# Pacing the Pool queue's gathers of source rows against the PE's progress through the counted groups

A Trainium2 kernel in raw Bass, reviewed for correctness before it was run.

## The reference

~~~python
import numpy as np
import jax
import jax.numpy as jnp
def _softmax(x, axis=-1):
    return jax.nn.softmax(x, axis=axis)
def _gelu(x):
    return jax.nn.gelu(x, approximate=True)
def _silu(x):
    return jax.nn.silu(x)
def _sigmoid(x):
    return jax.nn.sigmoid(x)
def _layernorm(x, axis=-1, eps=1e-05):
    m = jnp.mean(x, axis=axis, keepdims=True)
    v = jnp.var(x, axis=axis, keepdims=True)
    return (x - m) / jnp.sqrt(v + eps)
def _scatter_add(tgt, idx, src, axis=0):
    return tgt.at[idx].add(src)
def _segment_sum(src, seg, n):
    return jax.ops.segment_sum(src, seg, n)
kernel_name = 'mk_gnn_resnorm_d1_gnn_r8_f7e9a5'
def setup_inputs(seed: int=0):
    np.random.seed(seed)
    _w = jnp.asarray
    def _rec_inputs():
        import jax
        import jax.numpy as jnp
        _gk = jax.random.key(seed)
        x = -0.000202 + 1 * jax.random.normal(jax.random.fold_in(_gk, 1), (12500, 64), jnp.float32)
        src = jax.random.randint(jax.random.fold_in(_gk, 2), (400000,), 0, 12500, jnp.int32)
        dst = jax.random.randint(jax.random.fold_in(_gk, 3), (400000,), 0, 12500, jnp.int32)
        _o = jnp.argsort(dst, stable=True)
        src = src[_o]
        dst = dst[_o]
        edge_attr_64 = -8.16379e-05 + 0.999858 * jax.random.normal(jax.random.fold_in(_gk, 12), (400000, 64), jnp.float32)
        edge_weight1 = jax.random.uniform(jax.random.fold_in(_gk, 13), (400000, 1), jnp.float32, 0.0, 0.999999)
        return (x, src, dst, edge_attr_64, edge_weight1)
    x, src, dst, edge_attr_64, edge_weight1 = _rec_inputs()
    def _L0_gnn_setup():
        import jax, jax.numpy as jnp
        import numpy as np
        N_SRC = 12500
        N_DST = 12500
        N_EDGES = 200000
        HID = 64
        key = jax.random.key(seed)
        ks = jax.random.split(key, 7)
        feat_src = jax.random.normal(ks[0], (N_SRC, HID), dtype=jnp.float32)
        review_feat = jax.random.normal(ks[1], (N_EDGES, HID), dtype=jnp.float32)
        edge_w = jax.random.uniform(ks[2], (N_EDGES, 1), dtype=jnp.float32)
        bound = float(np.sqrt(6.0 / (HID + HID)))
        node_w = jax.random.uniform(ks[3], (HID, HID), dtype=jnp.float32, minval=-bound, maxval=bound)
        review_w = jax.random.uniform(ks[4], (HID, HID), dtype=jnp.float32, minval=-bound, maxval=bound)
        src_idx = jax.random.randint(ks[5], (N_EDGES,), 0, N_SRC, dtype=jnp.int32)
        dst_idx = jax.random.randint(ks[6], (N_EDGES,), 0, N_DST, dtype=jnp.int32)
        return {'feat_src': feat_src, 'review_feat': review_feat, 'edge_w': edge_w, 'node_w': node_w, 'review_w': review_w, 'src_idx': src_idx, 'dst_idx': dst_idx}
    _L0_gnn_all = _L0_gnn_setup()
    _L0_gnn_in = {k: v for k, v in _L0_gnn_all.items() if k in ('node_w', 'review_w')}
    del _L0_gnn_all
    return {'x': x, 'src': src, 'dst': dst, 'edge_attr_64': edge_attr_64, 'edge_weight1': edge_weight1, 'L0_gnn_node_w': _L0_gnn_in['node_w'], 'L0_gnn_review_w': _L0_gnn_in['review_w']}
def reference(x, src, dst, edge_attr_64, edge_weight1, L0_gnn_node_w, L0_gnn_review_w):
    import jax
    import jax.numpy as jnp
    def _L0_gnn_ref(feat_src, review_feat, edge_w, node_w, review_w, src_idx, dst_idx):
        import jax, jax.numpy as jnp
        import numpy as np
        N_SRC = 12500
        N_DST = 12500
        N_EDGES = 200000
        HID = 64
        h = feat_src @ node_w.T
        rf = review_feat @ review_w.T
        m = (h[src_idx] + rf) * edge_w
        return jax.ops.segment_sum(m, dst_idx, num_segments=N_DST)
    x = _layernorm(x + _L0_gnn_ref(x, edge_attr_64, edge_weight1, L0_gnn_node_w, L0_gnn_review_w, src, dst), axis=-1)
    return x
_drawn_inputs = setup_inputs
def setup_inputs(seed=0):
    import zlib
    import numpy as np
    out = dict(_drawn_inputs(seed))
    spreads = {}
    factors = {}
    for name, (base, spread) in spreads.items():
        noise = np.random.default_rng([zlib.crc32(name.encode()), seed]).standard_normal(out[name].shape)
        drawn = base * np.exp(spread * noise) if base else spread * noise
        out[name] = jnp.asarray(drawn.astype(out[name].dtype))
    for name, factor in factors.items():
        out[name] = (out[name] * factor).astype(out[name].dtype)
    return out
~~~

## The kernel before

This version passed the check below.

Parts that the change does not touch are left out, as marked.

~~~python
from collections import namedtuple
from contextlib import ExitStack
import concourse.bass as bass
from concourse import mybir
ALU = mybir.AluOpType
ACT = mybir.ActivationFunctionType
F32 = mybir.dt.float32
F16 = mybir.dt.float16
BF16 = mybir.dt.bfloat16
I32 = mybir.dt.int32
U32 = mybir.dt.uint32
AX_X = mybir.AxisListType.X
P = 128
LO_BITS = 7
TILES = 25
CHUNK_SLOTS = 2
PARTS = 5
PART_BUFS = 3
WIN = 128
WIN_SHIFT = 7
GT = 18
HOT_BUFS = 3
SPAN = 7
UT = 16
SLOTS = 4
BATCH = 4
CYCLE = 16
UNITS = 116
STEPS = (2, 1, 2, 1, 2, 2, 1, 2, 1, 2)
LATE_UNITS = 4
PAD = 32
BEGUN = 2
FAR = -1000.0
LN_EPS = 1e-5
def build(nc, x, src, dst, attr, weight, node_w, review_w, out):
    NODES, F = x.shape
    EDGES = src.shape[0]
    CHUNK = P * TILES
    ALL_CHUNKS = EDGES // CHUNK
    GROUP = GT * P
    UNIT = UT * P
    COUNTED_FROM = UNITS * UNIT
    COUNTED = (EDGES - COUNTED_FROM) // P
    GROUPS = (COUNTED - 1) // GT + 1
    GT0 = COUNTED - (GROUPS - 1) * GT
    PER_PART = TILES // PARTS
    NS = GT * SPAN
    HI = (NODES - 1) // P + 1
    HALF = HI * SPAN // 2
    ROUND_GROUPS = len(STEPS)
    ROUNDS = (GROUPS - 1) // ROUND_GROUPS - 1
    BT = BATCH * UT
    BATCHES = UNITS // BATCH
    QUADS = P // PAD
    BLOCKS_U = UT // QUADS
    assert EDGES == ALL_CHUNKS * CHUNK and 2 * F == P
    assert sum(STEPS) == CYCLE and CYCLE == 4 * BATCH and SLOTS == BATCH and UNITS % BATCH == 0
    assert GROUPS - 1 == (ROUNDS + 1) * ROUND_GROUPS and UNITS == (ROUNDS + 1) * CYCLE + LATE_UNITS
    assert GT0 >= HOT_BUFS and GT % HOT_BUFS == 0 and UNITS <= P and GROUPS <= P
    assert TILES == PARTS * PER_PART and WIN == 1 << WIN_SHIFT and P == 1 << LO_BITS
    assert HI % 2 == 0 and HALF <= 512 and HI * SPAN <= 2048 and NS <= P and ALL_CHUNKS <= P
    MAX_WINDOWS = (NODES - 1) // WIN + 1
    ALL_WINDOWS = MAX_WINDOWS * ALL_CHUNKS
    late_rows = range(((UNITS - LATE_UNITS) * UNIT * NODES // EDGES - WIN) // P,
                      (UNITS * UNIT * NODES // EDGES + 2 * WIN) // P + 1)
    LATE_NODES = (late_rows[0] * P, (late_rows[-1] + 1) * P)
    J = 8
    middle = late_rows[len(late_rows) // 2]
    edges = sorted({*range(0, late_rows[0], J), late_rows[0], middle, *range(late_rows[-1] + 1, HI, J), HI})
    blocks = [(h, until - h) for h, until in zip(edges, edges[1:])]
    BLOCKS = len(blocks)
    late = [b for b, (h, _) in enumerate(blocks) if h in late_rows]
    early = [b for b in range(BLOCKS) if b not in late]
    ACT_BLOCKS = len(early) // 2 + 1
    assert late_rows[-1] + 1 < NODES // P and late_rows[0] > 0
    BY_P = NODES // P
    G_DST_DMAS = 1 + (GT - 1) // GT0 + 1
    with ExitStack() as ctx:
        def sb(name, shape, dt=F32):
            return ctx.enter_context(nc.sbuf_tensor(name, shape, dt))
        def ps(name, shape, dt=F32):
            return ctx.enter_context(nc.psum_tensor(name, shape, dt))
        def sem(name):
            return ctx.enter_context(nc.semaphore(name))
        sums = sb("sums", [P, NODES + WIN])
        rows = sb("rows", [P, SLOTS, UT, 2 * F])
        stage = [sb(f"stage{b}", [BT, 2, P], I32) for b in range(2)]
        stage_w = [sb(f"stage_w{b}", [BT, P]) for b in range(2)]
        unit_src = sb("unit_src", [BT, P])
        unit_rel = sb("unit_rel", [BT, P])
        unit_first = sb("unit_first", [BT, 1])
        first_at = sb("first_at", [BT, 2, BATCH * BLOCKS_U])
        first_mask = sb("first_mask", [BT, 2, BATCH * BLOCKS_U])
        quad_of = sb("quad_of", [BT, P])
        all_ones = sb("all_ones", [BT, P])
        part_i = sb("part_i", [P, 2], I32)
        part_f = sb("part_f", [P, 3])
        src_cols = sb("src_cols", [P, BATCH, BT], I32)
        rel_cols = sb("rel_cols", [P, BATCH, 2, BT])
        slot_dst = sb("slot_dst", [P, BATCH, BATCH * BLOCKS_U])
        unit_hot = [sb(f"unit_hot{b}", [P, UT, PAD]) for b in range(2)]
        slot_hot = [sb(f"slot_hot{b}", [P, BLOCKS_U, WIN]) for b in range(2)]
        unit_slots = [sb(f"unit_slots{b}", [P, BLOCKS_U * 2 * F]) for b in range(2)]
# ... lines 104 to 128 left out
        eps = sb("eps", [P, 1])
        group_tab = sb("group_tab", [1, GROUPS], I32)
        unit_tab = sb("unit_tab", [1, UNITS], I32)
        flag_tab = sb("flag_tab", [1, 2], I32)
        room = counts[:, :, :].rearrange("p h n -> p (h n)")
        def part(at, np_, shape, dt=F32):
# ... lines 135 to 137 left out
            flat = room[0:np_, at:at + size]
            flat = flat.bitcast(dt) if dt != F32 else flat
            return at + size, flat.rearrange("p (a b) -> p a b", a=shape[0])
        at, g_dst = part(0, GROUPS, [GT, P], I32)
        at, g_lo_hi = part(at, GROUPS, [2, GT])
        at, g_wide = part(at, GROUPS, [2, GT])
        at, g_bad = part(at, GROUPS, [1, 8])
        at, u_dst = part(at, UNITS, [UT, P], I32)
        at, u_lo_hi = part(at, UNITS, [2, UT])
        at, u_wide = part(at, UNITS, [2, UT])
        at, u_bad = part(at, UNITS, [1, 8])
        at, u_last = part(at, UNITS, [1, 1])
        at, slot_far = part(at, NS, [2, GT])
        at, bad_row = part(at, 1, [1, GROUPS + UNITS])
        at, u_rows = part(at, 1, [2, UNITS])
        at, g_worst = part(at, 1, [1, 2])
# ... lines 154 to 190 left out
        batch_ps = attr_ps[:, P:P + 3 * BT]
        first_ps = attr_ps[:, P + 3 * BT:P + 3 * BT + BATCH * BLOCKS_U]
        window_ps = unit_ps
        REL_COL = (W0 + 1) * GT
# ... lines 195 to 213 left out
        attr_landed = [sem(f"attr_landed{s}") for s in range(SLOTS)]
        gathers_begun = sem("gathers_begun")
        gathered = [sem(f"gathered{s}") for s in range(SLOTS)]
        unit_hot_made = sem("unit_hot_made")
# ... lines 218 to 235 left out
        g_rows_landed = sem("g_rows_landed")
        g_attr_landed = sem("g_attr_landed")
        prepared = sem("prepared")
        prep_step = sem("prep_step")
        turned = sem("turned")
        cols_ready = sem("cols_ready")
        hot_rel_ready = sem("hot_rel_ready")
        hot_ready = sem("hot_ready")
        counted = sem("counted")
        counts_read = sem("counts_read")
        attr_read = sem("attr_read")
        x_summed = sem("x_summed")
        x_read = sem("x_read")
        slots_turned = sem("slots_turned")
        slots_read = sem("slots_read")
        slots_hot = sem("slots_hot")
        slots_multiplied = sem("slots_multiplied")
        sums_ready = sem("sums_ready")
        out_multiplied = sem("out_multiplied")
        out_added = sem("out_added")
        totals_ready = sem("totals_ready")
        centred = sem("centred")
        squared = sem("squared")
        var_ready = sem("var_ready")
        std_ready = sem("std_ready")
        rstd_ready = sem("rstd_ready")
        act_scaled = sem("act_scaled")
        pool_scaled = sem("pool_scaled")
        stored = sem("stored")
        block = ctx.enter_context(nc.Block())
        def by_partition(dram, c):
            return dram[bass.ds(c * CHUNK, CHUNK)].rearrange("(p k) -> p k", k=TILES)
        def tiles_of(g):
            return GT0 if isinstance(g, int) and g == 0 else GT
        def edges_of(g):
            if isinstance(g, int) and g == 0:
                return bass.ds(COUNTED_FROM, GT0 * P)
            return bass.ds(COUNTED_FROM + GT0 * P + (g - 1) * GROUP, GROUP)
        def tiles_before(g):
            return 0 if isinstance(g, int) and g == 0 else (g - 1) * GT + GT0
        weights = weight.rearrange("e a -> (e a)")
        def is_narrow(eng):
            return eng.value_load(flag_tab[0:1, 0:1], min_val=0, max_val=1)
        def is_calm(eng):
            return eng.value_load(flag_tab[0:1, 1:2], min_val=0, max_val=1)
        Unit = namedtuple("Unit", "u i b")
        Batch = namedtuple("Batch", "q buf stage k")
        Step = namedtuple("Step", "g units batch added")
        def unit_at(r, i):
            return Unit(r * CYCLE + i, i % CYCLE, r * BATCH + i // BATCH)
        def batch_at(r, c):
            return Batch(r * BATCH + c, c % BATCH, c % 2, r * (BATCH // 2) + c // 2)
        def round_steps(r):
            i, adds = 0, r * (CYCLE + ROUND_GROUPS) + 1
            for n, size in enumerate(STEPS):
                units = [unit_at(r, k) for k in range(i, i + size)]
                begun = [k // BATCH for k in range(i, i + size) if k % BATCH == 0]
                batch = batch_at(r, begun[0] + 2) if begun else None
                if isinstance(r, int) and batch and batch.q >= BATCHES:
                    batch = None
                yield Step(r * ROUND_GROUPS + n + 1, units, batch, adds)
                i += size
                adds += size + 1
        last_units = [unit_at(ROUNDS + 1, i) for i in range(LATE_UNITS)]
        last_adds = (ROUNDS + 1) * (CYCLE + ROUND_GROUPS) + 1
        def each_unit(eng, do):
            with eng.Fori(0, ROUNDS + 1) as r:
                for i in range(CYCLE):
                    do(unit_at(r, i))
            for unit in last_units:
                do(unit)
        def at_chunk_slot(c):
            return c, c % CHUNK_SLOTS, c // CHUNK_SLOTS
        def each_chunk(eng, do):
            with eng.Fori(0, ALL_CHUNKS // CHUNK_SLOTS) as r:
                for s in range(CHUNK_SLOTS):
                    do(r * CHUNK_SLOTS + s, s, r)
            assert ALL_CHUNKS % CHUNK_SLOTS == 1
            return do(*at_chunk_slot(ALL_CHUNKS - 1))
        @block.sync
        def _(sp):
            def load_batch(batch):
                if not isinstance(batch.q, int) or batch.q >= 2:
                    sp.wait_ge(batch_turned, batch.q - 1)
                edges = bass.ds(batch.q * (BT * P), BT * P)
                for n, dram in enumerate((src, dst)):
                    sp.dma_start(stage[batch.stage][:, n, :], dram[edges].rearrange("(t e) -> t e", e=P)
                                 ).then_inc(batch_landed[batch.stage], 16)
                sp.dma_start(stage_w[batch.stage][:, :], weights[edges].rearrange("(t e) -> t e", e=P)
                             ).then_inc(batch_landed[batch.stage], 16)
            def load_attr(unit):
                s = unit.i % SLOTS
                if not isinstance(unit.u, int) or unit.u >= SLOTS:
                    sp.wait_ge(unit_summed, unit.u - SLOTS + 1 + BEGUN)
                sp.dma_start(rows[:, s, :, F:2 * F],
                             attr[bass.ds(unit.u * UNIT, UNIT), :].rearrange("(t e) f -> e t f", e=P)
                             ).then_inc(attr_landed[s], 16)
            def load_unit(unit):
                if unit.i % BATCH == 0:
                    c = unit.i // BATCH
                    batch = Batch(unit.b + 1, (c + 1) % BATCH, (c + 1) % 2, None)
                    if not isinstance(unit.b, int) or 2 <= batch.q < BATCHES:
                        load_batch(batch)
                load_attr(unit)
# ... lines 340 to 345 left out
                             attr[bass.ds(c * CHUNK, CHUNK), :].rearrange("(p k) f -> p k f", k=TILES)
                             ).then_inc(edge_landed[s], 16)
            for c in range(2):
                load_batch(batch_at(0, c))
            sp.dma_start(u_dst, dst[0:COUNTED_FROM].rearrange("(u t e) -> u t e", t=UT, e=P)).then_inc(u_dst_loaded, 16)
            sp.dma_start(g_dst[1:GROUPS, :, :], dst[COUNTED_FROM + GT0 * P:EDGES].rearrange(
                "(g t e) -> g t e", t=GT, e=P)).then_inc(g_dst_loaded, 16)
            for t0 in range(0, GT, GT0):
                n = min(GT0, GT - t0)
                sp.dma_start(g_dst[0:1, t0:t0 + n, :], dst[COUNTED_FROM:COUNTED_FROM + n * P].rearrange(
                    "(a t e) -> a t e", a=1, e=P)).then_inc(g_dst_loaded, 16)
            sp.dma_start(w_both[:, 0:F], node_w).then_inc(w_loaded, 16)
            sp.dma_start(w_both[:, F:2 * F], review_w).then_inc(w_loaded, 16)
            for i in range(SLOTS):
                load_attr(unit_at(0, i))
            sp.wait_ge(tables_ready, 1)
            with sp.If(is_narrow(sp) == 1):
                for i in range(SLOTS, CYCLE):
                    load_unit(unit_at(0, i))
                with sp.Fori(1, ROUNDS + 1) as r:
                    for i in range(CYCLE):
                        load_unit(unit_at(r, i))
                for unit in last_units:
                    load_unit(unit)
            with sp.Else():
                for s in range(SLOTS):
                    sp.wait_ge(attr_landed[s], 16)
                    sp.wait_ge(gathered[s], 16 * UT)
                sp.dma_start(dst_i[:, 0, :], dst.rearrange("(c e) -> c e", e=CHUNK)).then_inc(chunk_dst_loaded, 16)
                each_chunk(sp, load_chunk)
            for n, b in enumerate(early + late):
                h0, j = blocks[b]
                if n < ACT_BLOCKS:
                    sp.wait_ge(act_scaled, n + 1)
                else:
                    sp.wait_ge(pool_scaled, n - ACT_BLOCKS + 1)
                whole = min(j, BY_P - h0)
                if whole:
                    sp.dma_start(out[h0 * P:(h0 + whole) * P, :].rearrange("(h l) f -> l h f", l=P),
                                 x_tab[:, h0:h0 + whole, :]).then_inc(stored, 16)
                if whole < j:
                    sp.dma_start(out[BY_P * P:NODES, :], x_tab[0:NODES - BY_P * P, BY_P, :]).then_inc(stored, 16)
            sp.wait_ge(stored, 16 * (sum(h0 < BY_P for h0, _ in blocks) + (BY_P < HI)))
        @block.gpsimd
        def _(pool):
            def gather_unit(unit):
                s, c = unit.i % SLOTS, unit.i // BATCH
                pool.wait_ge(src_ready, unit.b + 1)
                if not isinstance(unit.u, int) or unit.u >= SLOTS:
                    pool.wait_ge(unit_summed, unit.u - SLOTS + 1 + BEGUN)
                pool.sem_inc(gathers_begun, 1)
                for t in range(UT):
                    k = unit.i % BATCH * UT + t
                    pool.indirect_dma_start(
                        out=rows[:, s, t, 0:F], out_offset=None, in_=x,
                        in_offset=bass.IndirectOffsetOnAxis(ap=src_cols[:, c, k:k + 1].bitcast(U32), axis=0),
                    ).then_inc(gathered[s], 16)
            def gather_chunk(c, s, r):
                pool.wait_ge(src_landed[s], (r + 1) * 16)
                pool.wait_ge(slot_free[s], r + 1)
                pool.sem_inc(gathers_begun, 1)
                for k in range(TILES):
                    pool.indirect_dma_start(
                        out=chunk_rows[:, s, k, 0:F], out_offset=None, in_=x,
                        in_offset=bass.IndirectOffsetOnAxis(ap=src_sb[:, s, k:k + 1].bitcast(U32), axis=0),
                    ).then_inc(chunk_gathered[s][k // PER_PART], 16)
            pool.memset(ident[:, :], 0.0).then_inc(masks_made, 1)
            pool.memset(first_mask[:, 0, :], 1.0).then_inc(masks_made, 1)
            pool.memset(first_mask[:, 1, :], 0.0).then_inc(masks_made, 1)
            pool.iota(quad_of[:, :], pattern=[[1, QUADS], [0, PAD]], base=0, channel_multiplier=0,
                      allow_small_or_imprecise_dtypes=True).then_inc(masks_made, 1)
            pool.iota(part_i[:, 0:1], pattern=[[0, 1]], base=0, channel_multiplier=1).then_inc(masks_made, 1)
            pool.iota(column[:, :], pattern=[[1, WIN]], base=0, channel_multiplier=0,
                      allow_small_or_imprecise_dtypes=True).then_inc(masks_made, 1)
            pool.wait_ge(masks_made, 6)
            pool.affine_select(out=ident[:, :], in_=ident[:, :], compare_op=ALU.not_equal, fill=1.0,
                               base=0, pattern=[[-1, P]], channel_multiplier=1).then_inc(masks_made, 1)
            pool.affine_select(out=first_mask[:, 0, :], in_=first_mask[:, 0, :], compare_op=ALU.is_ge, fill=0.0,
                               base=0, pattern=[[-QUADS, BATCH * BLOCKS_U]], channel_multiplier=1
                               ).then_inc(masks_made, 1)
            pool.affine_select(out=first_mask[:, 1, :].rearrange("p (u b) -> p u b", u=BATCH),
                               in_=first_mask[:, 1, :].rearrange("p (u b) -> p u b", u=BATCH),
                               compare_op=ALU.not_equal, fill=-1.0,
                               base=0, pattern=[[-UT, BATCH], [0, BLOCKS_U]], channel_multiplier=1
                               ).then_inc(masks_made, 1)
            pool.wait_ge(masks_made, 9)
            pool.affine_select(out=first_mask[:, 0, :], in_=first_mask[:, 0, :], compare_op=ALU.is_ge, fill=0.0,
                               base=QUADS - 1, pattern=[[QUADS, BATCH * BLOCKS_U]], channel_multiplier=-1
                               ).then_inc(masks_made, 1)
            pool.memset(spread[:, :], 1.0).then_inc(pool_made, 1)
            pool.memset(fold[:, :], 0.0).then_inc(pool_made, 1)
            pool.iota(count16[:, :], pattern=[[1, HI * SPAN]], base=0, channel_multiplier=0,
                      allow_small_or_imprecise_dtypes=True).then_inc(pool_made, 1)
            pool.iota(slot_far[:, 0, :], pattern=[[-SPAN, GT]], base=0, channel_multiplier=1,
                      allow_small_or_imprecise_dtypes=True).then_inc(pool_made, 1)
            pool.wait_ge(pool_made, 4)
            pool.affine_select(out=fold[:, :], in_=fold[:, :], compare_op=ALU.not_equal, fill=1.0,
                               base=0, pattern=[[-1, F]], channel_multiplier=1).then_inc(pool_made, 1)
# ... lines 444 to 453 left out
            with pool.If(is_narrow(pool) == 1):
                for i in range(SLOTS, CYCLE):
                    gather_unit(unit_at(0, i))
                with pool.Fori(1, ROUNDS + 1) as r:
                    for i in range(CYCLE):
                        gather_unit(unit_at(r, i))
                for unit in last_units:
                    gather_unit(unit)
            with pool.Else():
                for s in range(SLOTS):
                    pool.wait_ge(attr_landed[s], 16)
                    pool.wait_ge(gathered[s], 16 * UT)
                each_chunk(pool, gather_chunk)
            for n, b in enumerate((early + late)[ACT_BLOCKS:]):
# ... lines 468 to 473 left out
        def _(dve):
# ... lines 475 to 480 left out
            def prepare_batch(batch):
                dve.wait_ge(batch_landed[batch.stage], (batch.k + 1) * 48)
                if not isinstance(batch.q, int) or batch.q >= 1:
                    dve.wait_ge(batch_turned, batch.q)
                src_i, dst_i = stage[batch.stage][:, 0, :], stage[batch.stage][:, 1, :]
# ... lines 486 to 494 left out
            def make_unit_hot(unit):
                h, k = unit.i % 2, unit.i % BATCH * UT
                dve.wait_ge(batch_read, unit.b + 1)
                dve.wait_ge(unit_summed, unit.u - 1 + BEGUN)
                hot = unit_hot[h][:, :, 0:SPAN]
                rel, w = (rel_cols[:, unit.i // BATCH, n, k:k + UT].unsqueeze(2).to_broadcast([P, UT, SPAN])
                          for n in range(2))
                dve.tensor_tensor(hot, column[:, 0:SPAN].unsqueeze(1).to_broadcast([P, UT, SPAN]), rel, ALU.is_equal
                                  ).then_inc(unit_hot_made, 1)
                dve.wait_ge(unit_hot_made, unit.u * 2 + 1)
                dve.tensor_tensor(hot, hot, w, ALU.mult).then_inc(unit_hot_made, 1)
            def make_slot_hot(unit):
                k = unit.i % BATCH * BLOCKS_U
                dve.wait_ge(batch_read, unit.b + 1)
                dve.wait_ge(unit_multiplied, unit.u - 1 + BEGUN)
                dve.tensor_tensor(slot_hot[unit.i % 2][:, :, :],
                                  column[:, :].unsqueeze(1).to_broadcast([P, BLOCKS_U, WIN]),
                                  slot_dst[:, unit.i // BATCH, k:k + BLOCKS_U].unsqueeze(2).to_broadcast(
                                      [P, BLOCKS_U, WIN]), ALU.is_equal).then_inc(slot_hot_made, 1)
            def copy_unit(unit):
# ... lines 515 to 522 left out
            def add_chunk(c, s, r, first=None):
# ... lines 524 to 531 left out
                with dve.Fori(first, until) as w:
# ... lines 533 to 546 left out
                    to = nc.s_assert_within(
                        base + (w - first) * WIN, 0, NODES - 1, skip_runtime_bounds_check_because=
                        "a chunk's last window begins at or before its largest dst, which is a node")
                    dve.tensor_tensor(sums[:, bass.ds(to, WIN)], sums[:, bass.ds(to, WIN)],
                                      window_ps[:, 0:WIN], ALU.add).then_inc(window_added, 1)
                dve.sem_inc(slot_free[s], 1)
                return until
            def make_chunk_tables():
                dve.wait_ge(chunk_dst_loaded, 16)
# ... lines 556 to 571 left out
                for s in range(CHUNK_SLOTS):
                    dve.sem_inc(slot_free[s], 1)
                dve.sem_inc(window_added, 1)
                dve.sem_inc(left_ready, 1)
                dve.sem_inc(chunk_tables, 1)
            def prepare(g):
                nt = tiles_of(g)
                dve.wait_ge(g_rows_landed, (g + 1) * 48)
                if not (isinstance(g, int) and g == 0):
                    dve.wait_ge(turned, g)
                src_i, dst_i, w_i = g_idx[0:nt, 0, :], g_idx[0:nt, 1, :], g_w[0:nt, :]
                cut, pack, parts = w_cut[0:nt, :, :], packed[0:nt, :, :], hi_lo[0:nt, :, :]
# ... lines 584 to 598 left out
            def make_hot(g, tiles):
                n0 = tiles_before(g)
                for t in tiles:
                    h = t % HOT_BUFS
                    if t >= HOT_BUFS:
                        dve.wait_ge(counted, n0 + t - HOT_BUFS + 1)
                    dve.tensor_scalar(hot_key[h][:, :], count16[:, :], cols[:, KEY, t:t + 1], None, ALU.is_equal)
                    made = dve.scalar_tensor_tensor(
# ... lines 607 to 609 left out
            def begin_hot(g):
                dve.wait_ge(cols_ready, g + 1)
                n0, nt = tiles_before(g), tiles_of(g)
                if not (isinstance(g, int) and g == 0):
                    dve.wait_ge(counted, n0)
                rel = hot_rel[:, 0:nt, :]
                dve.tensor_tensor(rel, column[:, 0:SPAN].unsqueeze(1).to_broadcast([P, nt, SPAN]),
# ... lines 617 to 632 left out
            def total_nodes():
                dve.wait_ge(x_tab_loaded, 32 if NODES % P else 16)
                for h0, j in blocks:
                    made = dve.tensor_reduce(x_total[:, h0:h0 + j], x_tab[:, h0:h0 + j, :], AX_X, ALU.add)
# ... lines 637 to 663 left out
            def sums_are_ready(adds):
                dve.wait_ge(added, adds)
                dve.sem_inc(sums_ready, 1)
            dve.wait_ge(masks_made, 6)
            step(dve.tensor_scalar(part_i[:, 1:2], part_i[:, 0:1], QUADS - 1, None, ALU.bitwise_and))
# ... lines 669 to 721 left out
            dve.wait_ge(rows_turned, 1)
            at_ = GROUPS + UNITS
            dve.tensor_copy(bad_row[:, 0, :], row_ps[0:1, 0:at_])
            dve.tensor_copy(group_tab[:, :], row_ps[0:1, at_:at_ + GROUPS])
            dve.tensor_copy(u_rows, row_ps[0:1, at_ + GROUPS:at_ + GROUPS + 2 * UNITS].rearrange(
                "p (a u) -> p a u", a=2))
            step(dve.tensor_copy(unit_tab[:, :], row_ps[0:1, at_ + GROUPS:at_ + GROUPS + UNITS]))
            dst_of_late = u_rows[:, :, UNITS - LATE_UNITS:UNITS]
            dve.tensor_scalar(calm[:, 0, :], dst_of_late[:, 0, :], float(LATE_NODES[0]), None, ALU.is_ge)
# ... lines 731 to 745 left out
            with dve.If(narrow == 1):
# ... lines 747 to 753 left out
                def step_of(at, ahead):
# ... lines 755 to 772 left out
                    make_slots_hot(g)
                    if not (isinstance(g, int) and g == GROUPS - 1):
                        prepare(g + 1)
                        if at.batch:
# ... lines 777 to 785 left out
                total_nodes()
                add_slots(GROUPS - 1, last_adds)
                make_slot_hot(last_units[0])
                make_unit_hot(last_units[1])
                make_slot_hot(last_units[1])
                dve.wait_ge(x_summed, GROUPS)
                calm_now = is_calm(dve)
                with dve.If(calm_now == 1):
# ... lines 794 to 805 left out
                with dve.If(calm_now == 0):
                    dve.sem_inc(sums_ready, 1)
                    finish(early, 0)
            with dve.Else():
# ... lines 810 to 812 left out
                dve.wait_ge(window_added, until + 1)
                dve.sem_inc(sums_ready, 2)
                finish(early, 0)
            finish(late, len(early))
        @block.scalar
        def _(act):
# ... lines 819 to 834 left out
            def read_cols(g):
                act.wait_ge(turned, g + 1)
                if not isinstance(g, int) or g >= 1:
                    act.wait_ge(slots_hot, g)
                nt = tiles_of(g)
# ... lines 840 to 846 left out
            def read_counts(g, tiles):
                n0 = tiles_before(g)
                for t in tiles:
                    act.wait_ge(counted, n0 + t + 1)
                    if t == 0 and not (isinstance(g, int) and g == 0):
                        act.wait_ge(x_summed, g)
                    act.activation(
                        counts[:, :, t * SPAN:(t + 1) * SPAN].rearrange("p (a h) d -> p a h d", a=2),
# ... lines 855 to 864 left out
            def read_x_sums(g):
                act.wait_ge(x_summed, g + 1)
                ns = tiles_of(g) * SPAN
                act.activation(x_sums[:, 0:ns], x_sums_ps[:, 0:ns], ACT.Copy).then_inc(x_read, 1)
            act.sem_inc(unit_copied, BEGUN)
            load_rows(0)
            load_attr(0)
# ... lines 872 to 881 left out
            with act.If(is_narrow(act) == 1):
# ... lines 883 to 890 left out
                def step_of(at):
# ... lines 892 to 898 left out
                    read_attr(g)
                    if not (isinstance(g, int) and g == GROUPS - 1):
                        load_attr(g + 1)
                        if at.batch:
                            read_batch(at.batch)
                        read_cols(g + 1)
                        if not (isinstance(g, int) and g == GROUPS - 2):
                            load_rows(g + 2)
                    read_x_sums(g)
# ... lines 908 to 910 left out
                for at in round_steps(ROUNDS):
                    step_of(at)
                read_slots(GROUPS - 1)
            def square_and_root(n):
                h0, j = blocks[(early + late)[n]]
# ... lines 916 to 933 left out
        def _(pe):
            def turn_batch(batch):
                pe.wait_ge(batch_prepared, batch.q + 1)
                if not isinstance(batch.q, int) or batch.q >= 1:
                    pe.wait_ge(batch_read, batch.q)
                    pe.wait_ge(src_ready, batch.q)
# ... lines 940 to 944 left out
            def sum_unit(unit):
                s, h = unit.i % SLOTS, unit.i % 2
                pe.wait_ge(unit_hot_made, unit.u * 2 + 2)
                pe.wait_ge(attr_landed[s], (unit.b + 1) * 16)
                pe.wait_ge(gathered[s], (unit.b + 1) * (16 * UT))
                pe.wait_ge(unit_copied, unit.u + BEGUN)
                for b in range(BLOCKS_U):
# ... lines 952 to 964 left out
            def sum_chunk(c, s, r, first=None):
# ... lines 966 to 968 left out
                with pe.Fori(first, until) as w:
                    pe.wait_ge(edge_landed[s], (r + 1) * 48)
                    pe.wait_ge(window_added, w + 1)
                    for k in range(TILES):
# ... lines 973 to 976 left out
                        done = pe.matmul(window_ps[:, 0:WIN], chunk_rows[:, s, k, :],
                                         scatter[:, q % PART_BUFS, i * WIN:(i + 1) * WIN],
                                         start=(k == 0), stop=(k == TILES - 1))
                        if i == PER_PART - 1 and q < PARTS - PART_BUFS:
                            done.then_inc(part_used[q], 1)
                    done.then_inc(window_summed, 1)
                return until
            def turn_cols(g):
                pe.wait_ge(prepared, g + 1)
                if not isinstance(g, int) or g >= 1:
                    pe.wait_ge(cols_ready, g)
                nt = tiles_of(g)
                pe.matmul(turn_ps[0:nt * SPAN, REL_COL:REL_COL + 1], spread[0:nt, 0:nt * SPAN], tile_first[0:nt, 0:1],
                          start=True, stop=True)
                for q in range(W0):
                    pe.transpose(turn_ps[:, q * GT:q * GT + nt], packed[0:nt, q, :], ident[0:nt, 0:nt])
                pe.transpose(turn_ps[:, W0 * GT:W0 * GT + nt], g_w[0:nt, :], ident[0:nt, 0:nt]).then_inc(turned, 1)
            def count_tiles(g, tiles):
                n0 = tiles_before(g)
                for t in tiles:
                    h, b = t % HOT_BUFS, t % 2
                    pe.wait_ge(hot_ready, n0 + t + 1)
                    if t % 2 == 0:
                        until = min(t + 2, tiles_of(g))
                        pe.matmul(attr_ps[0:(until - t) * F, t * SPAN:until * SPAN],
                                  g_attr[:, t:until, :].rearrange("p t f -> p (t f)"),
                                  hot_rel[:, t:until, :].rearrange("p t d -> p (t d)"), start=True, stop=True)
                    if not (isinstance(g, int) and n0 + t < 2):
                        pe.wait_ge(counts_read, n0 + t - 1)
                    for i in range(3):
                        for a in range(2):
                            last = pe.matmul(count_ps[b][:, a, 0:HALF], hot_lo[h][:, i, :],
                                             hot_key[h][:, a * HALF:(a + 1) * HALF], start=(i == 0), stop=(i == 2))
                    last.then_inc(counted, 1)
            def wait_attr(g):
                pe.wait_ge(g_attr_landed, (g + 1) * 16)
                if not isinstance(g, int) or g >= 1:
                    pe.wait_ge(attr_read, g)
            def sum_x(g, batch=None):
                ns = tiles_of(g) * SPAN
                pe.wait_ge(counts_read, tiles_before(g) + tiles_of(g))
                if not isinstance(g, int) or g >= 1:
                    pe.wait_ge(slots_read, g)
                for hi in range(HI):
                    if hi == HI // 2:
                        if batch:
                            pe.wait_ge(attr_read, g + 1)
                            turn_batch(batch)
                        if not (isinstance(g, int) and g == GROUPS - 1):
                            turn_cols(g + 1)
                    half = hi % 2
                    done = pe.matmul(x_sums_ps[half * F:(half + 1) * F, 0:ns], x_tab[:, hi, :], counts[:, hi, 0:ns],
                                     start=(hi < 2), stop=(hi >= HI - 2))
                done.then_inc(x_summed, 1)
            def turn_slots(g):
                pe.wait_ge(x_read, g + 1)
# ... lines 1033 to 1042 left out
            def multiply_out(which, before, ready):
                pe.wait_ge(sums_ready, ready)
                for n, b in enumerate(which, before):
# ... lines 1046 to 1051 left out
                    last.then_inc(out_multiplied, 1)
            pe.sem_inc(unit_summed, BEGUN)
            pe.sem_inc(unit_multiplied, BEGUN)
            pe.wait_ge(masks_made, 10)
            turn_batch(batch_at(0, 0))
# ... lines 1057 to 1059 left out
            at_ = 0
            for col, n in ((g_bad[:, 0, 7:8], GROUPS), (u_bad[:, 0, 7:8], UNITS), (g_lo_hi[:, 0, 0:1], GROUPS),
                           (u_lo_hi[:, 0, 0:1], UNITS), (u_last[:, 0, :], UNITS)):
                turned_row = pe.matmul(row_ps[0:1, at_:at_ + n], col, ident[0:n, 0:n], start=True, stop=True)
# ... lines 1064 to 1069 left out
            with pe.If(is_narrow(pe) == 1):
# ... lines 1071 to 1073 left out
                count_tiles(0, range(GT0))
                pe.wait_ge(x_tab_loaded, 32 if NODES % P else 16)
                sum_x(0)
                def step_of(at, turned_batch):
# ... lines 1078 to 1111 left out
            with pe.Else():
                pe.wait_ge(x_tab_loaded, 32 if NODES % P else 16)
                pe.wait_ge(g_attr_landed, 16)
                pe.wait_ge(chunk_cols, 1)
# ... lines 1116 to 1124 left out
INPUTS = ["x", "src", "dst", "edge_attr_64", "edge_weight1", "L0_gnn_node_w", "L0_gnn_review_w"]
def kernel(**inputs):
# ... lines 1127 to 1131 left out
    for name in INPUTS:
        a = np.ascontiguousarray(inputs[name])
        arrays[name] = a
        args.append(nc.dram_tensor(name, a.shape, mybir.dt.from_np(a.dtype), kind="ExternalInput").ap())
    out = nc.dram_tensor("out", arrays["x"].shape, F32, kind="ExternalOutput").ap()
# ... lines 1137 to 1140 left out
~~~

## The change

The indirect gathers for a unit used to be issued in one burst as soon as the row slot was free. The change splits each unit's sixteen gathers into four quarters. Each quarter waits until the PE has reached the matching point of its schedule, two units ahead of use: a finished `sum_x`, a counted tile, or the turning of the next group's columns. This spreads gather traffic evenly beside the other DMA loads.

~~~diff
--- before.py
+++ after.py
@@ -27,8 +27,12 @@
 CYCLE = 16
 UNITS = 116
 STEPS = (2, 1, 2, 1, 2, 2, 1, 2, 1, 2)
 LATE_UNITS = 4
+QUARTERS = 4
+LEAD = 8
+AT_FIRST = 0.09
+AT_TILE = 0.034
 PAD = 32
 BEGUN = 2
 FAR = -1000.0
 LN_EPS = 1e-5
@@ -277,13 +281,13 @@
         def is_narrow(eng):
             return eng.value_load(flag_tab[0:1, 0:1], min_val=0, max_val=1)
         def is_calm(eng):
             return eng.value_load(flag_tab[0:1, 1:2], min_val=0, max_val=1)
-        Unit = namedtuple("Unit", "u i b")
+        Unit = namedtuple("Unit", "u i b r")
         Batch = namedtuple("Batch", "q buf stage k")
         Step = namedtuple("Step", "g units batch added")
         def unit_at(r, i):
-            return Unit(r * CYCLE + i, i % CYCLE, r * BATCH + i // BATCH)
+            return Unit(r * CYCLE + i, i % CYCLE, r * BATCH + i // BATCH, r)
         def batch_at(r, c):
             return Batch(r * BATCH + c, c % BATCH, c % 2, r * (BATCH // 2) + c // 2)
         def round_steps(r):
             i, adds = 0, r * (CYCLE + ROUND_GROUPS) + 1
@@ -387,15 +391,29 @@
                     sp.dma_start(out[BY_P * P:NODES, :], x_tab[0:NODES - BY_P * P, BY_P, :]).then_inc(stored, 16)
             sp.wait_ge(stored, 16 * (sum(h0 < BY_P for h0, _ in blocks) + (BY_P < HI)))
         @block.gpsimd
         def _(pool):
+            def wait_progress(unit, quarter):
+                steps_ahead, at = divmod(((unit.i * QUARTERS + quarter - LEAD) * ROUND_GROUPS) / (CYCLE * QUARTERS), 1)
+                g = unit.r * ROUND_GROUPS + int(steps_ahead) + 1
+                if isinstance(g, int) and (g < 1 or g >= GROUPS):
+                    return
+                t = int((at - AT_FIRST) / AT_TILE)
+                if at < AT_FIRST:
+                    pool.wait_ge(x_summed, g)
+                elif t < GT:
+                    pool.wait_ge(counted, tiles_before(g) + t + 1)
+                else:
+                    pool.wait_ge(turned, g + 2)
             def gather_unit(unit):
                 s, c = unit.i % SLOTS, unit.i // BATCH
                 pool.wait_ge(src_ready, unit.b + 1)
                 if not isinstance(unit.u, int) or unit.u >= SLOTS:
                     pool.wait_ge(unit_summed, unit.u - SLOTS + 1 + BEGUN)
-                pool.sem_inc(gathers_begun, 1)
                 for t in range(UT):
+                    if t % (UT // QUARTERS) == 0:
+                        wait_progress(unit, t // (UT // QUARTERS))
+                        pool.sem_inc(gathers_begun, 1)
                     k = unit.i % BATCH * UT + t
                     pool.indirect_dma_start(
                         out=rows[:, s, t, 0:F], out_offset=None, in_=x,
                         in_offset=bass.IndirectOffsetOnAxis(ap=src_cols[:, c, k:k + 1].bitcast(U32), axis=0),
~~~

## The check

The check is the build for the chip, then a run in the instruction-level simulator with its race detector on. The run must end, and the outputs must be finite and agree with the reference within bounds. The ways it can end:

A. it passes
B. a data race: two accesses to the same memory (SBUF, PSUM or DRAM) that nothing orders, a PSUM bank conflict among them
C. a semaphore race: a wait that different increments can meet, or an increment or clear that is not ordered with a wait and can change what the wait sees
D. deadlock or hang: instructions wait on each other for ever, whether the build finds the cycle, the simulator stops, or the run times out
E. NaN or inf turns up in an output or on the way
F. wrong values: finite, but they differ from the reference by more than the check allows
G. a read of memory that was never written or still holds another tile's data, or an access out of bounds
H. the build refuses the kernel: no space, an operand or instruction that the hardware rules do not allow, or a check of the builder such as low-precision accumulation
I. the chip stops the program with an error

## The review, before the run

**Row slots and index columns.** From unit 4 on, `rows[:, s, t, 0:F]` is still written only after `pool.wait_ge(unit_summed, unit.u - SLOTS + 1 + BEGUN)`. It is read only after `pe.wait_ge(gathered[s], (unit.b + 1) * (16 * UT))`. Each unit still gives 16 increments of 16. `src_cols` is still guarded by `src_ready`. The new waits only delay gathers, so no ordering edge is lost.

**`gathers_begun`.** It now rises four times per unit. No wait on it appears in the shown code. A hidden wait used as a throttle would only pass earlier.

**Semaphore kind.** In the code shown, `x_summed`, `counted` and `turned` are incremented only by PE instructions in program order. Pool is one more waiter, and no clears are added.

**Types and shapes.** `Unit` gains a field and is built only in `unit_at`. `unit.i` and `quarter` are Python integers. Only `g` may be a runtime expression, as in other waits.

**Lead inside the rounds.** Quarter 3 of unit `i` sits at 0.625·(i − 1.25) steps. Against the cumulative `STEPS` starts 0, 2, 3, 5, 6, 8, 10, 11, 13, 14, this always falls in a step before the one that sums the unit. Examples: unit 3 waits in step 1 and is used in step 2; unit 9 waits in step 4 and is used in step 5. No cycle is visible there, although the body of PE's `step_of` is hidden.

**Prologue.** The `Else` branch's waits on `gathered[s]` imply that units 0 to 3 are gathered before the branch. Units 0 and 1 give `g < 1` and return. Unit 2 quarter 0 waits for `x_summed >= 1`, which PE produces only in its narrow branch. A wide input would hang here. The test data is sorted with about 32 edges per node, so 128 edges span about five nodes against `SPAN = 7`, and the narrow branch is expected.

**The tail, which deserves the least trust.** Numbers:
- `COUNTED = (400000 - 116*2048)/128 = 1269`, so `GROUPS = 71`, `GT0 = 9` and `ROUNDS = 6`.
- `last_units` have `r = 7` and `i = 0..3`.

`turned` rises once per `turn_cols`. One call must be the opening `turn_cols(0)` in the hidden prologue. The rest come from `sum_x(g)` under `if not (isinstance(g, int) and g == GROUPS - 1)`, for g = 0 to 69. The final value is 71. DVE's `prepare(g + 1)` has the same exclusion, so there is no group 71 to turn.

Waits of the last units:
- i=0, quarters 0 and 1: positions −1.25 and −1.094, `g = 69`, t = 19 and 24, `turned >= 71`. Reachable.
- i=0, quarter 2: `g = 70`, `at = 0.0625`, `x_summed >= 70`. Reachable.
- i=0 quarter 3 and i=1 quarters 0 to 2: tiles 3, 8, 12 and 17 of group 70. The largest is `counted >= 9 + 69*18 + 18 = 1269`, exactly the total. Reachable.
- i=1, quarter 3: (4+3−8)·10/64 = −0.15625, so `divmod` gives (−1, 0.84375) and `g = 70 - 1 + 1 = 70`. The test `g >= GROUPS` is false because 70 < 71. `t = int(0.75375/0.034) = 22`, not below `GT`, so the code takes `pool.wait_ge(turned, g + 2)`, that is `turned >= 72`.
- i=2 and i=3: `g >= 71`, so they return.

`turned` never reaches 72. Pool stops before the last four gathers of unit 113. `gathered[1]` stays short, so `sum_unit` for that unit waits on PE for ever. The later units and the output wait behind it. The guard excludes groups beyond the last one, but the third kind of wait refers to group `g + 1`, which does not exist for `g = GROUPS - 1`.

No earlier race or wrong value is visible on the way there.

Chances: A 2%, B 1%, C 1%, D 93%, E 0.5%, F 0.5%, G 0.5%, H 1%, I 0.5%.

Forecast: D

## The result

The version deadlocked.

~~~text
DeadlockException: Deadlock detected!
simulate(): machine quiescent with 6 timeline(s) still parked — deadlock:
  core 0 I-16690: parked on SemWait { wait: SyncWait { sync_type: semaphore, id: 126, ant_name: Some("gathered1"), wait_mode: sem_ge_imm, wait_value: Some(7424), wait_reg: None }, receive_overhead_ns: 12 }
  core 0 I-2584: parked on SemWait { wait: SyncWait { sync_type: semaphore, id: 169, ant_name: Some("turned"), wait_mode: sem_ge_imm, wait_value: Some(72), wait_reg: None }, receive_overhead_ns: 8 }
  core 0 I-405: parked on SemWait { wait: SyncWait { sync_type: semaphore, id: 192, ant_name: Some("pool_scaled"), wait_mode: sem_ge_imm, wait_value: Some(1), wait_reg: None }, receive_overhead_ns: 0 }
  core 0 I-6726: parked on SemWait { wait: SyncWait { sync_type: semaphore, id: 131, ant_name: Some("unit_summed"), wait_mode: sem_ge_imm, wait_value: Some(116), wait_reg: None }, receive_overhead_ns: 7 }
  core 0 I-6728: parked on DeviceAcquire { device: Engine { engine: DVE, component: WAIT_STAGE }, role: OTHER, parts: DeviceParts { mask: 65535, mode: 0 } }
  core 0 I-9275: parked on SemWait { wait: SyncWait { sync_type: semaphore, id: 184, ant_name: Some("out_added"), wait_mode: sem_ge_imm, wait_value: Some(13), wait_reg: None }, receive_overhead_ns: 4 }
  The program has branches, so an instruction said to be still to come may never run.
  Core 0: PL is stuck at I-2584 (EventSemaphore, just before kernel.py:417): turned (Sem169) is 71 and must be >= 72. Everything found on this core that adds to it has run; PE I-16176 (Matmult, kernel.py:1011) is the last in program order.
  Core 0: PE is stuck at I-16690 (EventSemaphore, just before kernel.py:972): gathered1 (Sem126) is 7360 and must be >= 7424. PL I-2587 (DMACopy, kernel.py:417) would add 16, but comes 2 instructions after I-2584, where PL is stuck; 3 more instructions would add to it.
  Core 0: ACT is stuck at I-9275 (EventSemaphore, just before kernel.py:937): out_added (Sem184) is 12 and must be >= 13. DVE I-6814 (TensorTensor, kernel.py:670) would add 1, but comes 39 instructions after I-6726, where DVE is stuck; 25 more instructions would add to it.
  Core 0: DVE is stuck at I-6726 (TensorCopy, kernel.py:534): unit_summed (Sem131) is 115 and must be >= 116. PE I-16706 (Matmult, kernel.py:972) would add 1, but comes 16 instructions after I-16690, where PE is stuck; 2 more instructions would add to it.
[cut]
~~~

## The repair

A later version passed the same check. Against the failing version:

~~~diff
--- before.py
+++ after.py
@@ -396,19 +396,19 @@
                 steps_ahead, at = divmod(((unit.i * QUARTERS + quarter - LEAD) * ROUND_GROUPS) / (CYCLE * QUARTERS), 1)
                 g = unit.r * ROUND_GROUPS + int(steps_ahead) + 1
                 if isinstance(g, int) and (g < 1 or g >= GROUPS):
                     return
                 t = int((at - AT_FIRST) / AT_TILE)
                 if at < AT_FIRST:
                     pool.wait_ge(x_summed, g)
                 elif t < GT:
                     pool.wait_ge(counted, tiles_before(g) + t + 1)
-                else:
+                elif not isinstance(g, int) or g + 1 < GROUPS:
                     pool.wait_ge(turned, g + 2)
             def gather_unit(unit):
                 s, c = unit.i % SLOTS, unit.i // BATCH
                 pool.wait_ge(src_ready, unit.b + 1)
                 if not isinstance(unit.u, int) or unit.u >= SLOTS:
                     pool.wait_ge(unit_summed, unit.u - SLOTS + 1 + BEGUN)
                 for t in range(UT):
                     if t % (UT // QUARTERS) == 0:
                         wait_progress(unit, t // (UT // QUARTERS))
~~~

## Why

The fault is the last arm of `wait_progress`. `pool.wait_ge(turned, g + 2)` means "the columns of group `g + 1` have been turned". The guard above it, `g < 1 or g >= GROUPS`, tests only that `g` itself lies from 1 to `GROUPS - 1`.

Numbers: `COUNTED` is 1269, so `GROUPS` is 71 and the groups are 0 to 70. `sum_x(g)` calls `turn_cols(g + 1)` except for `g == GROUPS - 1`, so the last group turned is 70. The tool confirms the total: `turned (Sem169) is 71 and must be >= 72`, with "Everything found on this core that adds to it has run".

The last units have `r = 7`. For unit 113 (`i = 1`), quarter 3, the position is (4 + 3 − 8)·10/64 = −0.15625.
- `divmod` gives −1 and 0.84375, so `g` = 70 − 1 + 1 = 70, and the guard lets it through.
- `t` = int(0.75375 / 0.034) = 22, which is not below `GT`, so Pool waits for 72.

The gather semaphore fixes the place independently. Unit 113 has `b = 28`, so PE needs 29·256 = 7424 on `gathered1`. Twenty-eight full units give 7168, and three quarters of four gathers add 192, which makes 7360. That is the value printed, so exactly the last quarter is missing.

In code order, Pool's unreachable wait stands before those four gathers. PE's last instruction that adds to `turned`, I-16176, stands before its wait I-16690 on `gathered1` and has already run. Pool therefore waits for an increment that no instruction will make, and PE waits for Pool. This is a wait without a producer, and the other engines queue behind it:
- DVE lacks `unit_summed` 116. The value 115 is `BEGUN` plus the 113 units 0 to 112.
- ACT lacks `out_added` 13, which DVE would supply after its stuck instruction.
- The only printed wait on `pool_scaled` is in the store loop on `sp`. Pool's scaling comes after its gathers.

The repair changes one line: `elif not isinstance(g, int) or g + 1 < GROUPS:`. For `g = 70` this arm issues no wait. Waits with a runtime `g` are kept. In the loop `r` is at most 6 and the step offset at most 8, so `g` is at most 69 and the wait at most 71, which is reachable. The two waits for `turned >= 71` in quarters 0 and 1 of unit 112 are kept as well.

This is a cure, because the impossible wait is gone. Data safety does not depend on it: `src_ready` and, from unit 4 on, the slot wait on `unit_summed` still precede each unit's gathers, and PE still waits for the full `gathered[s]` count. The last four gathers of unit 113 are not left unpaced either, since quarter 2 has already waited for `counted >= 1269`, the final count.

The `Unit` field `r`, the constants, the other two arms and the four increments of `gathers_begun` per unit did not have to change, although the constants and `r` decide which quarter meets the faulty arm. They stand unchanged in the version that passed.

The evidence does not settle the wide-input branch. There unit 2 would wait for `x_summed >= 1`, which the printed code produces only in the narrow branch, while part of Pool's prologue is left out. The repair does not touch that case (not run).

## On a chip

On a chip the kernel would hang as well, because Pool's wait needs a count that no instruction in the program supplies. The Trainium skill's page "Debugging Trainium Hangs" lists an unsatisfiable semaphore wait among the causes of kernel hangs; such an execute would run into the runtime's timeout. This rests on that page and the code, not on a run on hardware.

## The review in hindsight

The forecast and the cause were right. The deciding step was to list every compile-time wait of the last units with its semaphore and value, and to count the producers of `turned` separately. That exposed 72 against a total of 71, and it named unit 113, quarter 3, which the printed 7360 and 7424 bear out.

One sentence goes too far: "The later units and the output wait behind it." A wait for `pool_scaled` 1 is parked, and the only printed wait on that semaphore is in the store loop on `sp`, which reaches it only after the `act_scaled` waits of the first `ACT_BLOCKS` blocks. Those blocks had therefore been scaled and their stores issued before the stop. The order `early + late` and the condition `if n < ACT_BLOCKS` show that part of the output is stored without waiting for Pool's scaling.

## What to carry to other kernels

When a change adds waits on progress counters, compute the largest value each wait can ask for and compare it with the total number of increments, treating the first and last trips separately. A guard that shows group `g` exists does not cover a wait that refers to group `g + 1`. Where the producer skips its last iteration and nothing else supplies that increment, no wait that is reached may ask for it; the same exclusion in the waiter is one way to ensure this.
